# A change to a kernel

A Trainium2 kernel in raw Bass. Each change is traced through the code before it is run; then its result is given, and at the end why.

## The inputs

From the reference program:

~~~python
kernel_name = 'mk_adj_ffn_d1_adj_r2_495cfe'
_drawn_inputs = setup_inputs
def setup_inputs(seed: int=0):
    np.random.seed(seed)
    _w = jnp.asarray
    def _rec_inputs():
        import jax
        import jax.numpy as jnp
        _gk = jax.random.key(seed)
        x = 4.136e-05 + 0.9999 * jax.random.normal(jax.random.fold_in(_gk, 1), (2048, 256), jnp.float32)
        _a = jax.random.bernoulli(jax.random.fold_in(_gk, 2), 0.00195312, (2048, 2048))
        _a = jnp.logical_or(_a, jnp.swapaxes(_a, -1, -2))
        _af = _a.astype(jnp.float32)
        adj = _af
        return (x, adj)
    x, adj = _rec_inputs()
    def _L0_gnn_setup():
        import jax, jax.numpy as jnp
        import numpy as np
        N = 8192
        D_IN = 256
        D_OUT = 256
        AVG_DEG = 32.0
        key = jax.random.key(seed)
        k1, k2, k3, k4 = jax.random.split(key, 4)
        p = AVG_DEG / N
        adjacency = (jax.random.uniform(k1, (N, N)) < p).astype(jnp.float32)
        adjacency = jnp.maximum(adjacency, adjacency.T)
        node_degree = jnp.sum(adjacency, axis=1, keepdims=True) + 1.0
        x = jax.random.normal(k2, (N, D_IN), dtype=jnp.float32)
        W = jax.random.normal(k3, (D_IN, D_OUT), dtype=jnp.float32) * (1.0 / np.sqrt(D_IN))
        b = jax.random.normal(k4, (D_OUT,), dtype=jnp.float32) * 0.01
        return {'x': x, 'adjacency': adjacency, 'node_degree': node_degree, 'W': W, 'b': b}
    _L0_gnn_all = _L0_gnn_setup()
    _L0_gnn_in = {k: v for k, v in _L0_gnn_all.items() if k in ('W', 'b')}
    del _L0_gnn_all
    def _L0_ffn_setup():
        import jax, jax.numpy as jnp
        import numpy as np
        E = 8
        K = 1
        D = 256
        I = 1024
        B, T = (2, 1024)
        key = jax.random.key(seed)
        ks = jax.random.split(key, 7)
        s = 0.02
        x = jax.random.normal(ks[0], (B, T, D), jnp.float32)
        gate_w = jax.random.normal(ks[1], (E, D), jnp.float32) * s
        w1 = jax.random.normal(ks[2], (E, I, D), jnp.float32) * s
        w2 = jax.random.normal(ks[3], (E, D, I), jnp.float32) * s
        w3 = jax.random.normal(ks[4], (E, I, D), jnp.float32) * s
        sw1 = jax.random.normal(ks[5], (I, D), jnp.float32) * s
        sw2 = jax.random.normal(ks[6], (D, I), jnp.float32) * s
        return {'x': x, 'gate_w': gate_w, 'w1': w1, 'w2': w2, 'w3': w3, 'sw1': sw1, 'sw2': sw2}
    _L0_ffn_all = _L0_ffn_setup()
    _L0_ffn_in = {k: v for k, v in _L0_ffn_all.items() if k in ('gate_w', 'w1', 'w2', 'w3', 'sw1', 'sw2')}
    del _L0_ffn_all
    return {'x': x, 'adj': adj, 'L0_gnn_W': _L0_gnn_in['W'], 'L0_gnn_b': _L0_gnn_in['b'], 'L0_ffn_gate_w': _L0_ffn_in['gate_w'], 'L0_ffn_w1': _L0_ffn_in['w1'], 'L0_ffn_w2': _L0_ffn_in['w2'], 'L0_ffn_w3': _L0_ffn_in['w3'], 'L0_ffn_sw1': _L0_ffn_in['sw1'], 'L0_ffn_sw2': _L0_ffn_in['sw2']}
def setup_inputs(seed=0):
    import zlib
    import numpy as np
    out = dict(_drawn_inputs(seed))
    spreads = {}
    factors = {'L0_gnn_b': 8.0}
    for name, (base, spread) in spreads.items():
        noise = np.random.default_rng([zlib.crc32(name.encode()), seed]).standard_normal(out[name].shape)
        drawn = base * np.exp(spread * noise) if base else spread * noise
        out[name] = jnp.asarray(drawn.astype(out[name].dtype))
    for name, factor in factors.items():
        out[name] = (out[name] * factor).astype(out[name].dtype)
    return out
~~~

## The kernel

This version passes the check below. Parts that the changes do not touch are left out, as marked.

~~~python
from contextlib import ExitStack
import concourse.bass as bass
from concourse import mybir
F32 = mybir.dt.float32
F32R = mybir.dt.float32r
BF16 = mybir.dt.bfloat16
I32 = mybir.dt.int32
U32 = mybir.dt.uint32
ALU = mybir.AluOpType
ACT = mybir.ActivationFunctionType
AX_X = mybir.AxisListType.X
P = 128
BANK = 512
EPS = 1e-5
def gnn_moe(nc, x_in, adj_t, w_in, b_in, gate_t, experts, sw1_t, sw2_t, out):
    N, D = x_in.shape
    E = gate_t.shape[1]
    I = sw1_t.shape[1]
    NT = N // P
    KD = D // P
    NI = I // P
    QT = BANK // P
    NQ = NT // QT
    CJ = 2
    NC = NT // CJ
    RAW = 4
    TURN = NT - 4
    AR = 4
    HALF = 2 * P
# ... lines 30 to 48 left out
    def place(name, shape, dtype, at=None):
# ... lines 50 to 58 left out
    resid = place("resid", [P, NT, D], F32)
    y_at = [top[0]]
    rows = place("rows", [P, NT, ROW], F32)
    norm = rows[:, :, 0:D]
# ... lines 63 to 66 left out
    gel = place("gel", [P, 2, HALF], F32)
# ... lines 68 to 74 left out
    ident_r = place("ident_r", [P, P], F32R)
    ones = place("ones", [P, P], BF16)
    before = place("before", [P, P], BF16)
    gate_r = place("gate_r", [P, KD, 2 * E], F32R)
    gate_out = place("gate_out", [P, BANK], F32)
# ... lines 80 to 89 left out
    deg = place("deg", [P, QT], F32)
    dinv2 = place("dinv2", [P, QT], F32)
# ... lines 92 to 97 left out
    rank_base = place("rank_base", [P, E], F32)
# ... lines 99 to 121 left out
    sw2_r = place("sw2_r", [P, NI, 2, D], F32R)
    sil = place("sil", [P, I], F32, sw_at)
    hid = place("hid", [P, I], F32, sw_at)
    hidT_hi = place("hidT_hi", [P, NI, P], F32R, sw_at)
    hidT_lo = place("hidT_lo", [P, NI, P], F32R, sw_at)
# ... lines 127 to 130 left out
    zz = place("zz", [P, NT, 2, D], F32R, front)
    araw = place("araw", [P, RAW, CJ, BANK], F32, front)
    a_hi = place("a_hi", [P, AR, BANK], F32R, front)
    a_lo = place("a_lo", [P, AR, BANK], F32R, front)
    sw1_raw = place("sw1_raw", [P, KD, I], F32, front)
    sw2_raw = place("sw2_raw", [P, NI, D], F32, front)
# ... lines 137 to 141 left out
    xnT_hi = place("xnT_hi", [P, 2, KD, P], F32R, front)
    xnT_lo = place("xnT_lo", [P, 2, KD, P], F32R, front)
    agg = place("agg", [P, QT, D], F32, agg_at)
# ... lines 145 to 151 stand in the diff
    FIRST_ROWS = 3
# ... lines 153 to 164 stand in the diff
        bias_loaded = sem("bias_loaded")
        w_loaded = sem("w_loaded")
        shared_loaded = sem("shared_loaded")
        gate_loaded = sem("gate_loaded")
        adj_loaded = [sem(f"adj_loaded{r}") for r in range(RAW)]
# ... lines 170 to 174 left out
        dve_self = sem("dve_self")
# ... lines 176 to 185 left out
        bias_added = sem("bias_added")
        adj_hi_ok = sem("adj_hi_ok")
        adj_lo_ok = sem("adj_lo_ok")
        adj_counted = sem("adj_counted")
        agg_tile = sem("agg_tile")
        agg_sum = sem("agg_sum")
        deg_ps = sem("deg_ps")
        dinv_ok = sem("dinv_ok")
        agg_copied = sem("agg_copied")
        agg_free = sem("agg_free")
        xfT_ps = sem("xfT_ps")
        xfT_hi_ok = sem("xfT_hi_ok")
        xfT_lo_ok = sem("xfT_lo_ok")
        gate_ps = sem("gate_ps")
        gate_copied = sem("gate_copied")
        logit_ps = sem("logit_ps")
        logit_ok = sem("logit_ok")
        sh_ps = sem("sh_ps")
        sh_gelu = sem("sh_gelu")
        sh_hi = sem("sh_hi")
        sh_lo = sem("sh_lo")
        sh_used = sem("sh_used")
# ... lines 208 to 213 stand in the diff
        pos_ok = sem("pos_ok")
        counted = sem("counted")
        scattered = sem("scattered")
# ... lines 217 to 231 left out
        steps_done = sem("steps_done")
        y_copied = sem("y_copied")
        y_ok = sem("y_ok")
# ... lines 235 to 242 stand in the diff
            if isinstance(s, int) and s == 0:
                return bank[1][:, 0:D]
# ... lines 245 to 252 stand in the diff
            def rows_of_x(g):
                sp.dma_start(resid[:, g * QT:(g + 1) * QT, :],
                             x_in[g * QT * P:(g + 1) * QT * P, :].rearrange("(t p) d -> p t d", p=P)
                             ).then_inc(x_loaded[g], 16)
            def chunk(q, c, n):
                if n is not None:
                    sp.wait_ge(adj_lo_ok, (n - RAW + 1) * CJ)
                    sp.wait_ge(adj_counted, (n - RAW + 1) * CJ)
                src = adj_t[c * CJ * P:(c + 1) * CJ * P, bass.ds(q * BANK, BANK)]
                sp.dma_start(araw[:, c % RAW, :, :], src.rearrange("(j p) i -> p j i", p=P)
                             ).then_inc(adj_loaded[c % RAW], 16)
            rows_of_x(0)
            for c in range(NC):
                if c + 1 < NQ:
                    rows_of_x(c + 1)
                chunk(0, c, c if c >= RAW else None)
            with sp.Fori(1, NQ) as q:
                for c in range(NC):
                    chunk(q, c, q * NC + c)
            def rows_of_out(t):
                if t == 0:
                    sp.wait_ge(sh_free, 2 * 2 * NQ)
                sp.dma_start(out[t * P:(t + 1) * P, :], resid[:, t, :]).then_inc(x2_stored, 16)
# ... lines 276 to 299 left out
        def _(pool):
            selfs = [0]
            def then_wait(ins):
                selfs[0] += 1
                ins.then_inc(pool_self, 1)
# ... lines 305 to 332 left out
            def adj_low(u, n):
                pool.wait_ge(adj_hi_ok, n + 1)
                pool.tensor_tensor(a_lo[:, u % AR, :], araw[:, u // CJ, u % CJ, :],
                                   a_hi[:, u % AR, :].bitcast(F32), ALU.subtract).then_inc(adj_lo_ok, 1)
            def first_lows():
                pool.wait_ge(bias_loaded, 16)
                for t in range(NT):
                    adj_low(t % (RAW * CJ), t)
                    pool.wait_ge(z_copied, t + 1)
                    pool.tensor_tensor(norm[:, t, :], norm[:, t, :], bias[:], ALU.add).then_inc(bias_added, 1)
# ... lines 343 to 362 left out
            def low(e, slot, c, first=False):
# ... lines 364 to 373 left out
            def expert(e, slot, last=None, ahead=None, next_at=EC - 3):
                for c in range(EC):
# ... lines 376 to 383 left out
                    if c == next_at and ahead is not None:
                        pool.wait_ge(xsT_ps, ahead)
                        if static:
                            low(e, slot, c)
# ... lines 388 to 391 left out
                    low(e, slot, c)
            def scatter(q, first, last):
                pool.wait_ge(pos_ok, q + 1)
                for t in range(q * QT + first, q * QT + last):
# ... lines 396 to 399 left out
            adj_lows(1, 0, AR)
            for q in range(1, NQ):
                adj_lows(q, AR, NT)
                if q >= 2:
                    scatter(q - 2, 0, QT)
                if q < NQ - 1:
                    shared_lows((q - 1) * 2 * NI, NI)
                    for j in range(AR):
# ... lines 408 to 414 stand in the diff
            shared_lows(LAST + 8, 2)
            pool.wait_ge(ln_ready, 2 * NT)
            for h in range(3):
                expert_high(1, 1, h)
            for i in range(QT):
                scatter(2, i, i + 1)
                shared_lows(LAST + 10 + 2 * i, 2)
            for i in range(QT):
                scatter(3, i, i + 1)
                shared_lows(LAST + 18 + 2 * i, 2)
            pool.wait_ge(elo_ok, MORE)
            for c in range(MORE, EC):
                low(0, 0, c, True)
# ... lines 428 to 435 left out
            for s in range(STEPS):
                pool.wait_ge(token_ok, s + 1)
                pool.wait_ge(y_ok, s + 1)
                pool.indirect_dma_start(out=out, out_offset=bass.IndirectOffsetOnAxis(ap=row_token[:, s:s + 1], axis=0),
                                        in_=y_rows[:, s, :], in_offset=None, bounds_check=NT * P - 1,
                                        oob_is_err=False, compute_op=ALU.add).then_inc(out_stored, 16)
        @block.scalar
        def _(act):
# ... lines 444 to 451 left out
            def xn_high(t):
# ... lines 453 to 455 left out
                act.activation(xnT_hi[:, t % 2], bank[4 + t % 2][:, 0:D].rearrange("p (k n) -> p k n", k=KD),
                               ACT.Copy).then_inc(xnT_hi_ok, 1)
            def z_high(t):
                act.wait_ge(z_ps, t + 1)
                act.activation(zz[:, t, 0, :], bank[6 + t % 2][:, 0:D], ACT.Copy).then_inc(z_hi_ok, 1)
                act.activation(norm[:, t, :], bank[6 + t % 2][:, 0:D], ACT.Copy).then_inc(z_copied, 1)
            def adj_high(u, loads, used):
# ... lines 463 to 465 left out
                act.activation(a_hi[:, u % AR, :], araw[:, u // CJ, u % CJ, :], ACT.Copy).then_inc(adj_hi_ok, 1)
# ... lines 467 to 470 left out
            act.activation(ident_r[:], ident[:], ACT.Copy).then_inc(split_hi, 1)
            act.wait_ge(w_loaded, 16)
            act.activation(w_hi[:], w_raw[:], ACT.Copy).then_inc(split_hi, 1)
            xn_high(0)
            LATER = (6, 9)
            for t in range(NT):
# ... lines 477 to 480 left out
                adj_high(t % (RAW * CJ), t // (RAW * CJ) + 1, t - AR + 1 if t >= AR else None)
# ... lines 482 to 485 left out
                elif t == LATER[1]:
                    act.dma_start(sw2_raw[:], sw2_t.rearrange("(k p) n -> p k n", p=P)).then_inc(shared_loaded, 16)
            def adj_highs(q, first, last):
                for j in range(first, last):
                    n = q * NT + j
                    adj_high(n % (RAW * CJ), n // (RAW * CJ) + 1, n - AR + 1)
# ... lines 492 to 498 stand in the diff
            def xfT_highs(q):
                for b in range(2):
                    act.wait_ge(xfT_ps, 2 * q + b + 1)
                    act.activation(two_tiles(xfT_hi, q, b),
                                   xf_bank(q, b)[:, :].rearrange("p (t k n) -> p t k n", t=2, k=KD),
                                   ACT.Copy).then_inc(xfT_hi_ok, 1)
            def shared_blocks(first, n):
                def one(u, m, early):
# ... lines 507 to 513 stand in the diff
                    act.activation(gel_hi[:, u, :], gel[:, u, :], ACT.Copy).then_inc(sh_hi, 1)
                skip = 2 if first == 0 else 0
                for m in range(skip):
                    one(m, m, True)
                if n - skip == 2:
                    for u in range(2):
                        one(u, first + skip + u, False)
                else:
                    with act.Fori(0, (n - skip) // 2) as m:
                        for u in range(2):
                            one(u, m * 2 + (first + skip + u), False)
            def split_shared():
                act.wait_ge(gate_loaded, 16)
                act.wait_ge(dve_consts, 1)
                act.activation(gate_r[:, :, 0:E], gate_raw[:], ACT.Copy).then_inc(split_hi, 1)
                act.wait_ge(shared_loaded, 32)
                act.activation(sw1_hi[:], sw1_raw[:], ACT.Copy).then_inc(split_hi, 1)
                act.activation(sw2_r[:, :, 0, :], sw2_raw[:], ACT.Copy).then_inc(split_hi, 1)
            adj_highs(1, 0, AR)
            copy_sums(0)
            for q in range(1, NQ):
                if q == 1:
                    split_shared()
                adj_highs(q, AR, TURN)
                stds(NQ + q - 1)
                adj_highs(q, TURN, TURN + AR - 1)
                xfT_highs(q - 1)
                adj_highs(q, TURN + AR - 1, NT)
                copy_sums(q)
                load_table(ACT.Gelu)
# ... lines 544 to 546 left out
                if q < NQ - 1:
                    shared_blocks((q - 1) * 2 * NI, NI // 2)
                    tanh_of_z(q - 1)
                    shared_blocks((q - 1) * 2 * NI + NI // 2, NI // 2)
                    for j in range(AR):
                        adj_highs(q + 1, j, j + 1)
                        shared_blocks((q - 1) * 2 * NI + NI + j * NI // AR, NI // AR)
            shared_blocks(LAST, STD_AT)
            stds(2 * NQ - 1)
            tanh_of_z(NQ - 2)
            shared_blocks(LAST + STD_AT, XF_AT - STD_AT)
# ... lines 558 to 564 stand in the diff
            def rows_high(n):
                act.wait_ge(xsT_ps, n)
                act.activation(xsT_hi[:], xsT_in(n - 1).rearrange("p (k n) -> p k n", k=KD), ACT.Copy
                               ).then_inc(xsT_hi_ok, 1)
            def silus(s):
                for h in range(IH):
                    act.wait_ge(up_ps, s * IH + (h + 1))
                    act.activation(sil[:, h * BANK:(h + 1) * BANK], bank[h][:, :], ACT.Silu).then_inc(silu_ok, 1)
            def y_copy(s):
                act.wait_ge(steps_done, s + 2)
                act.activation(y_rows[:, bass.ds(s, 1), :].rearrange("p a d -> p (a d)"), bank[6][:, 0:D],
                               ACT.Copy).then_inc(y_copied, 1)
            def hid_highs(s):
                for h in range(IH):
                    act.wait_ge(hidT_ps, s * IH + (h + 1))
                    act.activation(hidT_hi[:, h * 4:(h + 1) * 4, :],
                                   bank[4 + h][:, :].rearrange("p (k n) -> p k n", n=P), ACT.Copy
                                   ).then_inc(hidT_hi_ok, 1)
            def step(s, u):
                if not isinstance(s, int) or s + 2 < STEPS:
# ... lines 585 to 587 left out
                if not isinstance(s, int) or s + 1 < STEPS:
# ... lines 589 to 605 left out
        def _(dve):
            selfs = [0]
            def chained(ins):
                selfs[0] += 1
                ins.then_inc(dve_self, 1)
            def settle():
                dve.wait_ge(dve_self, selfs[0])
# ... lines 613 to 623 left out
            def normalize(k, tiles_of, first=0, last=QT):
# ... lines 625 to 628 left out
                for i, t in list(enumerate(tiles_of))[first:last]:
                    dve.tensor_scalar(norm[:, t, :], resid[:, t, :], mv[:, i, 0:1], rstd[:, i:i + 1],
                                      ALU.subtract, ALU.mult).then_inc(ln_ready, 1)
# ... lines 632 to 642 left out
            def count_chunk(q, r, loads, n, first):
                dve.wait_ge(adj_loaded[r], loads * 16)
                into = count[:, q % 2, :, :]
                if first:
                    dve.tensor_scalar(into, araw[:, r, :, :], 0.0, None, ALU.not_equal).then_inc(adj_counted, CJ)
                else:
                    dve.wait_ge(adj_counted, n * CJ)
                    dve.scalar_tensor_tensor(into, araw[:, r, :, :], 0.0, into, ALU.not_equal, ALU.add
                                             ).then_inc(adj_counted, CJ)
# ... lines 652 to 658 left out
            for t in range(NT):
# ... lines 660 to 667 left out
                elif g < NQ:
# ... lines 669 to 672 left out
                if t % CJ == CJ - 1:
                    c = t // CJ
                    count_chunk(0, c % RAW, c // RAW + 1, c, c == 0)
            def split_shared():
                dve.wait_ge(split_hi, 3)
                dve.tensor_tensor(gate_r[:, :, E:2 * E], gate_raw[:], gate_r[:, :, 0:E].bitcast(F32),
# ... lines 679 to 684 left out
            def count_chunks(q, first, last):
                for c in range(first, last):
                    n = q * NC + c
# ... lines 688 to 713 stand in the diff
                    dve.tensor_tensor(two_tiles(xfT_lo, q, b),
                                      xf_bank(q, b)[:, :].rearrange("p (t k n) -> p t k n", t=2, k=KD),
                                      two_tiles(xfT_hi, q, b).bitcast(F32),
# ... lines 717 to 726 stand in the diff
                settle()
                dve.tensor_tensor(at, part(0), at, ALU.add).then_inc(logit_ok, 1)
            def add_shared(hq):
                dve.wait_ge(sh_used, (hq + 1) * NI)
                for k in range(2):
                    chained(dve.tensor_tensor(resid[:, hq * 2 + k, :], shared_bank(hq, k)[:, 0:D],
                                              resid[:, hq * 2 + k, :], ALU.add))
                settle()
                for k in range(2):
                    dve.tensor_tensor(resid[:, hq * 2 + k, :], shared_bank(hq, k)[:, D:2 * D],
                                      resid[:, hq * 2 + k, :], ALU.add).then_inc(sh_free, 1)
            def step(ins):
                chained(ins)
                settle()
# ... lines 741 to 744 left out
            def choose(q):
                at = logit[:, q * QT:(q + 1) * QT, :]
                less = e_less[:, 0:QT, :]
                dve.wait_ge(logit_ok, q + 1)
                step(dve.tensor_reduce(top1[:], at, AX_X, ALU.max))
                step(dve.tensor_tensor(hot[:], at, over_e(top1[:]), ALU.is_equal))
                step(dve.tensor_tensor(r_a[:], hot[:], less, ALU.mult))
                step(dve.tensor_reduce(choice[:], r_a[:], AX_X, ALU.min))
# ... lines 753 to 763 stand in the diff
                step(dve.tensor_scalar(weight[:, 2, :], weight[:, 1, :], -1.0, 1.0, ALU.mult, ALU.add))
                step(dve.reciprocal(weight[:, 2, :], weight[:, 2, :]))
                step(dve.scalar_tensor_tensor(weight[:, 2, :], weight[:, 1, :], 1.0, weight[:, 2, :],
                                              ALU.add, ALU.mult))
# ... lines 768 to 775 stand in the diff
                count_chunks(q, 0, RAW)
                if q > 1:
                    dve.wait_ge(ln_ready, NT + (q - 1) * QT)
                variances(group(q - 1))
# ... lines 780 to 801 stand in the diff
            def low_chunk(c):
                if c * ECW in EP:
                    dve.wait_ge(ehi_first[EP.index(c * ECW)], 16)
# ... lines 805 to 808 left out
            for c in range(EARLY):
                low_chunk(c)
            copy_gate(NQ - 1)
# ... lines 812 to 817 stand in the diff
            step(dve.tensor_tensor(counts[:], rank_base[:], first_row[:], ALU.subtract))
            step(dve.tensor_tensor(r_e[:], counts[:].rearrange("p (e a) -> p e a", a=1).to_broadcast([P, E, NT]),
                                   k128[:], ALU.is_gt))
            step(dve.tensor_reduce(tiles[:], r_e[:], AX_X, ALU.add))
            step(dve.tensor_scalar(tiles[:], tiles[:], 1.0, None, ALU.max))
            step(dve.tensor_tensor(r_e[:, :, 0:E], per_e(tiles[:], E), upto[:], ALU.mult))
            step(dve.tensor_reduce(ends[:], r_e[:, :, 0:E], AX_X, ALU.add))
            step(dve.tensor_tensor(r_s[:], per_e(ends[:], STEPS), s_iota[:], ALU.is_le))
            step(dve.tensor_reduce(step_f[:], r_s[:], AX_X, ALU.add))
            step(dve.tensor_scalar(step_i[:], step_f[:], float(E - 1), None, ALU.min))
            step(dve.tensor_scalar(step_slot[:], step_i[:], 1, None, ALU.bitwise_and))
            step(dve.tensor_scalar(step_f[:], step_f[:], float(E - 1), float(EC), ALU.min, ALU.mult))
            step(dve.tensor_scalar(step_chunks[:], step_f[:], float(EUP), None, ALU.add))
            step(dve.tensor_scalar(end_i[:], ends[:], 1.0, None, ALU.add))
            step(dve.tensor_scalar(gap[:], tiles[:], float(-P), float(REGION), ALU.mult, ALU.add))
            step(dve.tensor_tensor(r_s[:], r_s[:], per_e(gap[:], STEPS), ALU.mult))
            step(dve.tensor_reduce(step_f[:], r_s[:], AX_X, ALU.add))
            step(dve.tensor_tensor(step_f[:], step_f[:], step_at[:], ALU.add))
# ... lines 836 to 844 left out
            dve.wait_ge(sh_used, LAST + DVE_AT)
# ... lines 846 to 867 left out
            def y_add(s):
                dve.wait_ge(y_copied, s + 1)
                y = y_rows[:, bass.ds(s, 1), :].rearrange("p a d -> p (a d)")
                dve.tensor_tensor(y, bank[6][:, D:2 * D], y, ALU.add).then_inc(y_ok, 1)
# ... lines 872 to 888 left out
        def _(pe):
            def transposes(into, source):
                for k in range(KD):
                    ins = pe.transpose(into[:, k * P:(k + 1) * P], source[:, k * P:(k + 1) * P], ident[:])
                return ins
            def keep_clock_up(n):
                for _ in range(n):
                    pe.transpose(bank[0][:, 0:P], ident[:], ident[:])
            def xn_transpose(t):
# ... lines 898 to 900 left out
                transposes(bank[4 + t % 2], norm[:, t, :]).then_inc(xnT_ps, 1)
            def z_tile(t):
# ... lines 903 to 907 left out
                for k in range(KD):
                    for a, w in ((xnT_hi, w_hi), (xnT_lo, w_hi), (xnT_hi, w_lo)):
                        ins = pe.matmul(bank[6 + t % 2][:, 0:D], a[:, t % 2, k, :], w[:, k, :],
# ... lines 911 to 939 stand in the diff
            keep_clock_up(20)
            xn_transpose(0)
            pe.wait_ge(split_lo, 1)
            for t in range(NT):
                if t + 1 < NT:
                    xn_transpose(t + 1)
# ... lines 946 to 973 stand in the diff
                    ins = transposes(xf_bank(q, it // 2)[:, (it % 2) * D:(it % 2 + 1) * D], norm[:, t, :])
                    if it % 2:
                        ins.then_inc(xfT_ps, 1)
            def gate(q):
                if 0 < q < NQ - 1:
                    pe.wait_ge(sh_free, 2 * q * 2)
                pe.wait_ge(xfT_lo_ok, 2 * q + 2)
# ... lines 981 to 994 stand in the diff
                hq, ib = m // NI, m % NI
# ... lines 996 to 1019 stand in the diff
                              sw2_r[:, ib, :, :].rearrange("p h d -> p (h d)"), start=ib == 0, stop=False)
                    ins = pe.matmul(shared_bank(hq, k)[:, 0:D], gel_lo[:, m % 2, k * P:(k + 1) * P],
                                    sw2_r[:, ib, 0, :], start=False, stop=ib == NI - 1)
                ins.then_inc(sh_used, 1)
            def shared(first, n, between={}, to_end=True):
                for m in range(first, first + n + (2 if to_end else 0)):
                    if m - first in between:
                        between[m - first]()
                    if m < first + n:
                        shared_up(m)
                    if m >= first + 2:
                        shared_down(m - 2)
            def ranks(q):
                pe.wait_ge(hot_ok, q + 1)
                for it in range(QT):
                    into = rank_in(q, it * E, E)
                    pe.matmul(into, before[:], hot_b[:, q * QT + it, :], start=True, stop=it == 0)
                    for t in range(it):
                        pe.matmul(into, ones[:], hot_b[:, q * QT + t, :], start=False, stop=t == it - 1)
                for t in range(QT):
                    ins = pe.matmul(rank_in(q, QT * E, E), ones[:], hot_b[:, q * QT + t, :],
                                    start=t == 0, stop=t == QT - 1)
                ins.then_inc(rank_ps, 1)
# ... lines 1043 to 1058 stand in the diff
                chunks = pe.value_load(step_chunks[0:1, bass.ds(s, 1)], min_val=EUP, max_val=E * EC)
                slot = pe.value_load(step_slot[0:1, bass.ds(s, 1)], min_val=0, max_val=1)
                pe.wait_ge(elo_ok, chunks)
                pe.wait_ge(xsT_lo_ok, s + 1)
                for h in range(IH):
                    if not isinstance(s, int) or s > 0:
                        pe.wait_ge(hid_ok, s * IH + (h - 1))
                    for w in range(2):
                        n = 0
                        for k in range(KD):
                            at = (w * KD + k) * I + h * BANK
                            for a, part in ((xsT_hi, 0), (xsT_lo, 0), (xsT_hi, 1)):
                                ins = pe.matmul(bank[2 * w + h][:, :], a[:, k, :],
                                                ering[:, bass.ds(slot, 1), part, at:at + BANK].rearrange(
# ... lines 1073 to 1075 left out
                    ins.then_inc(up_ps, 1)
            def hid_transposes(s):
                for h in range(IH):
                    pe.wait_ge(hid_ok, s * IH + (h + 1))
                    if h == 1 and isinstance(s, int) and s == 0:
                        pe.wait_ge(xsT_lo_ok, 2)
                    for k in range(NI // IH):
                        ins = pe.transpose(bank[4 + h][:, k * P:(k + 1) * P],
                                           hid[:, h * BANK + k * P:h * BANK + (k + 1) * P], ident[:])
                    ins.then_inc(hidT_ps, 1)
            def down(s):
# ... lines 1087 to 1091 left out
                for k in range(NI):
                    if k % (NI // IH) == 0:
                        pe.wait_ge(hidT_lo_ok, s * IH + (k // (NI // IH) + 1))
                    w2 = ering[:, bass.ds(slot, 1), :, W2AT + k * D:W2AT + (k + 1) * D].rearrange("p a h n -> p (a h) n")
                    pe.matmul(bank[6][:, :], hidT_hi[:, k, :], w2, start=k == 0, stop=False)
                    ins = pe.matmul(bank[6][:, 0:D], hidT_lo[:, k, :],
# ... lines 1098 to 1100 left out
                ins.then_inc(steps_done, 1)
            pe.wait_ge(routed, 1)
            pe.wait_ge(sh_free, 2 * (2 * NQ - 1))
# ... lines 1104 to 1106 left out
            pe.transpose(bank[4][:, 0:P], ident[:], ident[:]).then_inc(steps_done, 1)
            rows_transpose(1, 1, 1)
            hid_transposes(0)
            def one_step(s, u, loads):
                up(s)
                if u == 1:
                    pe.wait_ge(sh_free, 2 * 2 * NQ)
                if loads is not None:
                    rows_transpose(s + 1, (u + 1) % XR, loads)
                else:
                    pe.transpose(bank[7][:, 0:P], ident[:], ident[:]).then_inc(xsT_ps, 1)
# ... lines 1118 to 1153 left out
~~~

## The check

Each version is built for the chip and then run in the instruction-level simulator with its race detector on. The run must end, and the outputs must be finite and agree with the reference within bounds. A version can fail by a data race, a semaphore race, a deadlock, NaN or inf, wrong values, a read of memory that it has not written, or a refusal by the build. The simulator fills memory that was never written with NaN and refuses most reads of bytes that still belong to an earlier tile.

## Change 1, to the kernel above

~~~diff
--- before.py
+++ after.py
@@ -145,7 +145,7 @@
     count = place("count", [P, 2, CJ, BANK], BF16, front)
     assert front[0] <= top[0], (front[0], top[0])
     LAST = (NQ - 2) * 2 * NI
-    EARLY_RANKS_AT, STD_AT, THIRD_RANKS_AT, XF_AT, GATE_AT, RANKS_AT = 5, 8, 9, 10, 13, 16
+    EARLY_RANKS_AT, STD_AT, THIRD_RANKS_AT, XF_AT, GATE_AT, RANKS_AT = 9, 8, 7, 10, 13, 16
     LATE_TANH_AT = 16
     DVE_AT = 26
     EARLY, MORE = 4, 8
@@ -153,12 +153,28 @@
     STORE_FROM = 2 * EC + ER
     with ExitStack() as ctx:
         bank = [ctx.enter_context(nc.psum_tensor(f"bank{i}", [P, BANK], F32)) for i in range(8)]
+        def acc(q, it):
+            return bank[(4 if q % 2 else 0) + it]
+        def other(q):
+            return 0 if q % 2 else 4
         def xf_bank(q, b):
-            return bank[(0 if q == NQ - 1 else 4) + b]
-        def logit_bank(q, b):
-            return bank[(0 if q == NQ - 1 else 6) + b]
+            return bank[other(q + 1) + b]
+        def gate_bank(q):
+            return bank[4 if q == NQ - 1 else other(q + 1) + 2]
+        def logit_in(q):
+            return bank[(4, 0, 7, 5)[q]][:, 0:QT * 2 * E]
+        def rank_in(q, first, n):
+            at = QT * 2 * E + first
+            return bank[(4, 0, 7, 5)[q]][:, at:at + n]
+        def degree_in(q):
+            return bank[other(q) + (3 if q > 0 else 1)][:, 0:QT]
+        def up_bank(m):
+            stage = min(m // (2 * NI), NQ - 2)
+            return bank[(4 if m >= (2 * NQ - 1) * NI else other(stage + 1)) + m % 2]
         def shared_bank(hq, k):
-            return bank[(6 if hq % 2 else 2) + k]
+            if hq % 2:
+                return acc(min(hq // 2 + 1, NQ - 1), 2 + k)
+            return bank[other(min(hq // 2, NQ - 2) + 1) + 2 + k]
         def sem(name):
             return ctx.enter_context(nc.semaphore(name))
         x_loaded = [sem(f"x_loaded{g}") for g in range(NQ)]
@@ -208,6 +224,7 @@
         sh_free = sem("sh_free")
         hot_ok = sem("hot_ok")
         rank_ps = sem("rank_ps")
+        rank_read = sem("rank_read")
         routed = sem("routed")
         z_top_ok = sem("z_top_ok")
         tanh_ok = sem("tanh_ok")
@@ -235,8 +252,6 @@
         token_ok = sem("token_ok")
         x2_stored = sem("x2_stored")
         out_stored = sem("out_stored")
-        def acc(it):
-            return bank[it]
         def two_tiles(xfT, q, b):
             return xfT[:, q % 2, :, b * HALF:(b + 1) * HALF].rearrange("p k (t n) -> p t k n", t=2)
         def xsT_in(s):
@@ -245,8 +260,6 @@
             if isinstance(s, int) and s == 1:
                 return bank[5][:, HALF:HALF + D]
             return bank[7][:, 0:D]
-        def rank_in(q, first, n):
-            return bank[0 if q == NQ - 1 else 6][:, first:first + n]
         block = ctx.enter_context(nc.Block())
         @block.sync
         def _(sp):
@@ -408,7 +421,8 @@
                         adj_lows(q + 1, j, j + 1)
                         shared_lows((q - 1) * 2 * NI + NI + j * NI // AR, NI // AR)
             shared_lows(LAST, 2)
-            pool.wait_ge(agg_free, NT)
+            pool.wait_ge(agg_sum, NQ)
+            pool.wait_ge(adj_counted, NQ * NT)
             for h in range(3):
                 expert_high(0, 0, h, ehi_first)
                 shared_lows(LAST + 2 + 2 * h, 2)
@@ -492,7 +506,7 @@
             def copy_sums(q):
                 act.wait_ge(agg_sum, q + 1)
                 for it in range(QT):
-                    act.activation(agg[:, it, :], acc(it)[:, 0:D], ACT.Copy).then_inc(agg_copied, 1)
+                    act.activation(agg[:, it, :], acc(q, it)[:, 0:D], ACT.Copy).then_inc(agg_copied, 1)
             def tanh_of_z(q):
                 act.wait_ge(z_top_ok, q + 1)
                 act.activation(weight[:, 1, :], weight[:, 0, :], ACT.Tanh, scale=0.5).then_inc(tanh_ok, 1)
@@ -507,7 +521,7 @@
                     act.wait_ge(sh_ps, m + 1)
                     if not early:
                         act.wait_ge(sh_lo, m - 1)
-                    act.activation(gel[:, u, :], bank[4 + u][:, 0:HALF], ACT.Gelu).then_inc(sh_gelu, 1)
+                    act.activation(gel[:, u, :], up_bank(first + u)[:, 0:HALF], ACT.Gelu).then_inc(sh_gelu, 1)
                     act.wait_ge(sh_gelu, m + 1)
                     if not early:
                         act.wait_ge(sh_used, m - 1)
@@ -558,7 +572,8 @@
             xfT_highs(NQ - 1)
             shared_blocks(LAST + XF_AT, LATE_TANH_AT - XF_AT)
             tanh_of_z(NQ - 1)
-            shared_blocks(LAST + LATE_TANH_AT, 4 * NI - LATE_TANH_AT - 2)
+            shared_blocks(LAST + LATE_TANH_AT, 3 * NI - LATE_TANH_AT)
+            shared_blocks(LAST + 3 * NI, NI - 2)
             def load_rows(s, u):
                 row = act.value_load(step_row[0:1, bass.ds(s, 1)], min_val=0, max_val=SPARE)
                 act.dma_start(xs[:, u, :], sorted_x[bass.ds(row, P), :]).then_inc(xs_loaded[u], 16)
@@ -688,26 +703,27 @@
                     count_chunk(q, c % RAW, n // RAW + 1, n, c == 0)
             def inverse_degree(q):
                 dve.wait_ge(deg_ps, q + 1)
-                chained(dve.tensor_scalar(deg[:], bank[5][:, 0:QT], 1.0, None, ALU.max))
+                chained(dve.tensor_scalar(deg[:], degree_in(q), 1.0, None, ALU.max))
                 settle()
                 dve.reciprocal(dinv2[:], deg[:]).then_inc(dinv_ok, 1)
-            def sum_halves(q):
-                for it in range(QT):
-                    dve.wait_ge(agg_copied, q * QT + it + 1)
-                    dve.tensor_tensor(agg[:, it, :], acc(it)[:, D:2 * D], agg[:, it, :], ALU.add
-                                      ).then_inc(agg_free, 1)
-            def finish_gnn(q):
-                dve.wait_ge(agg_free, (q + 1) * QT)
+            def first_products(q):
                 dve.wait_ge(dinv_ok, q + 1)
                 dve.wait_ge(bias_added, (q + 1) * QT)
                 for it, t in enumerate(group(q)):
-                    chained(dve.scalar_tensor_tensor(agg[:, it, :], agg[:, it, :], dinv2[:, it:it + 1],
-                                                     norm[:, t, :], ALU.mult, ALU.add))
+                    dve.wait_ge(agg_copied, q * QT + it + 1)
+                    low = acc(q, it)[:, D:2 * D]
+                    chained(dve.scalar_tensor_tensor(low, low, dinv2[:, it:it + 1], norm[:, t, :], ALU.mult, ALU.add))
+            def finish_gnn(q):
+                settle()
+                for it in range(QT):
+                    low = acc(q, it)[:, D:2 * D]
+                    chained(dve.scalar_tensor_tensor(low, agg[:, it, :], dinv2[:, it:it + 1], low,
+                                                     ALU.mult, ALU.add))
                 settle()
                 for it, t in enumerate(group(q)):
-                    chained(dve.scalar_tensor_tensor(resid[:, t, :], agg[:, it, :], 0.0, resid[:, t, :],
-                                                     ALU.max, ALU.add))
-                settle()
+                    dve.scalar_tensor_tensor(resid[:, t, :], acc(q, it)[:, D:2 * D], 0.0, resid[:, t, :],
+                                             ALU.max, ALU.add).then_inc(agg_free, 1)
+                dve.wait_ge(agg_free, (q + 1) * QT)
             def xfT_lows(q):
                 for b in range(2):
                     dve.wait_ge(xfT_hi_ok, 2 * q + b + 1)
@@ -717,10 +733,10 @@
                                       ALU.subtract).then_inc(xfT_lo_ok, 1)
             def copy_gate(q):
                 dve.wait_ge(gate_ps, q + 1)
-                dve.tensor_copy(gate_out[0:2 * E, :], logit_bank(q, 0)[0:2 * E, :]).then_inc(gate_copied, 1)
+                dve.tensor_copy(gate_out[0:2 * E, :], gate_bank(q)[0:2 * E, :]).then_inc(gate_copied, 1)
             def logits(q):
                 def part(w):
-                    return logit_bank(q, 1)[:, 0:QT * 2 * E].rearrange("p (t n) -> p t n", t=QT)[:, :, w * E:(w + 1) * E]
+                    return logit_in(q).rearrange("p (t n) -> p t n", t=QT)[:, :, w * E:(w + 1) * E]
                 at = logit[:, q * QT:(q + 1) * QT, :]
                 dve.wait_ge(logit_ps, q + 1)
                 chained(dve.tensor_copy(at, part(1)))
@@ -753,11 +769,13 @@
                 step(dve.tensor_tensor(hot[:], less, over_e(choice[:]), ALU.is_equal))
                 dve.tensor_copy(hot_b[:, q * QT:(q + 1) * QT, :], hot[:]).then_inc(hot_ok, 1)
                 dve.tensor_tensor(weight[:, 0, :], top1[:], top1[:], ALU.subtract).then_inc(z_top_ok, 1)
-            def place_rows(q):
+            def read_ranks(q):
                 dve.wait_ge(rank_ps, q + 1)
                 step(dve.tensor_tensor(r_a[:], rank_in(q, 0, QT * E).rearrange("p (t e) -> p t e", e=E),
                                        per_e(rank_base[:], QT), ALU.add))
-                chained(dve.tensor_tensor(rank_base[:], rank_in(q, QT * E, E), rank_base[:], ALU.add))
+                dve.tensor_tensor(rank_base[:], rank_in(q, QT * E, E), rank_base[:], ALU.add).then_inc(rank_read, 1)
+            def place_rows(q):
+                dve.wait_ge(rank_read, q + 1)
                 step(dve.tensor_tensor(r_a[:], r_a[:], hot[:], ALU.mult))
                 chained(dve.tensor_reduce(pos_f[:], r_a[:], AX_X, ALU.add))
                 dve.wait_ge(tanh_ok, q + 1)
@@ -768,8 +786,8 @@
                 step(dve.reciprocal(weight[:, 1, :], weight[:, 2, :]))
                 step(dve.tensor_tensor(rows[:, q * QT:(q + 1) * QT, D + 1], weight[:, 1, :], weight[:, 2, :], ALU.mult))
                 dve.tensor_copy(pos[:, q * QT:(q + 1) * QT], pos_f[:]).then_inc(pos_ok, 1)
-            sum_halves(0)
             inverse_degree(0)
+            first_products(0)
             finish_gnn(0)
             dve.wait_ge(consts, 11)
             for q in range(1, NQ):
@@ -780,22 +798,24 @@
                 if q == 1:
                     split_shared()
                 normalize(NQ + q - 1, group(q - 1))
+                count_chunks(q, RAW, NC - 2)
                 xfT_lows(q - 1)
-                count_chunks(q, RAW, NC)
-                sum_halves(q)
+                count_chunks(q, NC - 2, NC)
+                inverse_degree(q)
+                first_products(q)
                 copy_gate(q - 1)
-                inverse_degree(q)
+                finish_gnn(q)
                 logits(q - 1)
                 if q < NQ - 1:
                     choose(q - 1)
-                finish_gnn(q)
-                if q < NQ - 1:
+                    read_ranks(q - 1)
                     place_rows(q - 1)
                     add_shared(2 * (q - 1))
                     add_shared(2 * (q - 1) + 1)
             dve.wait_ge(ln_ready, NT + (NQ - 1) * QT)
+            choose(NQ - 2)
             variances(group(NQ - 1))
-            choose(NQ - 2)
+            read_ranks(NQ - 2)
             normalize(2 * NQ - 1, group(NQ - 1))
             place_rows(NQ - 2)
             xfT_lows(NQ - 1)
@@ -812,6 +832,7 @@
             logits(NQ - 1)
             choose(NQ - 1)
             add_shared(2 * (NQ - 2))
+            read_ranks(NQ - 1)
             place_rows(NQ - 1)
             settle()
             dve.tensor_copy(fill_row[:], rank_base[:]).then_inc(counted, 1)
@@ -911,29 +932,31 @@
                                         start=n == 0, stop=n == 3 * KD - 1)
                         n += 1
                 ins.then_inc(z_ps, 1)
-            def agg_part(j, s, n, first=False):
+            def agg_part(q, j, s, n, first=False):
                 pe.wait_ge(adj_lo_ok, n + 1)
                 zt = zz[:, bass.ds(j, 1), :, :].rearrange("p a h d -> p (a h d)")
                 for it in range(QT):
-                    if first and not (isinstance(n, int) and n == 0):
-                        pe.wait_ge(agg_free, n // NT * QT - QT + it + 1)
-                    if first and it == 2 and n >= 2 * NT:
-                        pe.wait_ge(sh_free, (2 * (n // NT - 2) + 1) * 2)
-                    pe.matmul(acc(it)[:, :], a_hi[:, s, it * P:(it + 1) * P], zt,
+                    if first and q == 1 and it == 1:
+                        pe.wait_ge(dinv_ok, 1)
+                    if first and q >= 2 and it == 0:
+                        pe.wait_ge(agg_free, (q - 1) * QT)
+                    if first and q >= 2 and it == 2:
+                        pe.wait_ge(sh_free, (2 * (q - 2) + 1) * 2)
+                    pe.matmul(acc(q, it)[:, :], a_hi[:, s, it * P:(it + 1) * P], zt,
                               start=first, stop=False)
-                    ins = pe.matmul(acc(it)[:, 0:D], a_lo[:, s, it * P:(it + 1) * P], zt[:, 0:D],
+                    ins = pe.matmul(acc(q, it)[:, 0:D], a_lo[:, s, it * P:(it + 1) * P], zt[:, 0:D],
                                     start=False, stop=False)
                 ins.then_inc(agg_tile, 1)
             def agg_end(q):
                 for it in range(QT):
-                    ins = pe.matmul(acc(it)[:, :], ident_r[:], zz[:, q * QT + it, :, :].rearrange("p h d -> p (h d)"),
+                    ins = pe.matmul(acc(q, it)[:, :], ident_r[:], zz[:, q * QT + it, :, :].rearrange("p h d -> p (h d)"),
                                     start=False, stop=True)
                 ins.then_inc(agg_sum, 1)
             def degrees(q):
                 pe.wait_ge(adj_counted, (q + 1) * NT)
                 for it in range(QT):
                     for j in range(CJ):
-                        ins = pe.matmul(bank[5][:, it:it + 1], count[:, q % 2, j, it * P:(it + 1) * P],
+                        ins = pe.matmul(degree_in(q)[:, it:it + 1], count[:, q % 2, j, it * P:(it + 1) * P],
                                         ones[:, 0:1], start=j == 0, stop=j == CJ - 1)
                 ins.then_inc(deg_ps, 1)
             pe.wait_ge(consts, 4)
@@ -946,28 +969,31 @@
                 z_tile(t)
                 if t >= 2:
                     pe.wait_ge(z_ok, t - 1)
-                    agg_part(t - 2, (t - 2) % AR, t - 2, t == 2)
+                    agg_part(0, t - 2, (t - 2) % AR, t - 2, t == 2)
             for t in range(NT - 2, NT):
                 pe.wait_ge(z_ok, t + 1)
-                agg_part(t, t % AR, t)
+                agg_part(0, t, t % AR, t)
+            degrees(0)
             pe.wait_ge(z_copied, NT)
             agg_end(0)
-            degrees(0)
             def agg_quarter(q):
                 for u in range(AR):
-                    agg_part(u, u, q * NT + u, u == 0)
+                    agg_part(q, u, u, q * NT + u, u == 0)
                 with pe.Fori(1, TURN // AR) as c:
                     for u in range(AR):
-                        agg_part(c * AR + u, u, c * AR + (q * NT + u))
+                        agg_part(q, c * AR + u, u, c * AR + (q * NT + u))
                 xf_transposes(q - 1)
                 for j in range(TURN, NT):
-                    agg_part(j, j % AR, q * NT + j)
+                    agg_part(q, j, j % AR, q * NT + j)
+                pe.wait_ge(xfT_lo_ok, 2 * q)
+                if q > 1:
+                    pe.wait_ge(sh_free, 4 * (q - 1))
+                degrees(q)
                 agg_end(q)
             def xf_transposes(q):
-                if q == NQ - 1:
-                    pe.wait_ge(agg_free, NT)
-                elif q > 0:
-                    pe.wait_ge(sh_gelu, 2 * q * NI)
+                pe.wait_ge(agg_free, (q + 1) * QT)
+                if 0 < q < NQ - 1:
+                    pe.wait_ge(pos_ok, q)
                 for it in range(QT):
                     t = q * QT + it
                     pe.wait_ge(ln_ready, NT + t + 1)
@@ -981,14 +1007,15 @@
                 n = 0
                 for k in range(KD):
                     for a in (xfT_hi, xfT_lo):
-                        ins = pe.matmul(logit_bank(q, 0)[0:2 * E, :], gate_r[:, k, :], a[:, q % 2, k, :],
+                        ins = pe.matmul(gate_bank(q)[0:2 * E, :], gate_r[:, k, :], a[:, q % 2, k, :],
                                         start=n == 0, stop=n == 2 * KD - 1)
                         n += 1
                 ins.then_inc(gate_ps, 1)
             def gate_back(q):
                 pe.wait_ge(gate_copied, q + 1)
+                pe.wait_ge(agg_free, min(q + 2, NQ) * QT)
                 for it in range(QT):
-                    ins = pe.transpose(logit_bank(q, 1)[:, it * 2 * E:(it + 1) * 2 * E],
+                    ins = pe.transpose(logit_in(q)[:, it * 2 * E:(it + 1) * 2 * E],
                                        gate_out[0:2 * E, it * P:(it + 1) * P], ident[0:2 * E, 0:2 * E])
                 ins.then_inc(logit_ps, 1)
             def shared_up(m):
@@ -996,24 +1023,28 @@
                 q, half = hq // 2, hq % 2
                 if m >= 2:
                     pe.wait_ge(sh_gelu, m - 1)
+                if m == (2 * NQ - 1) * NI:
+                    pe.wait_ge(pos_ok, NQ)
                 n = 0
                 for k in range(KD):
                     for w, a in ((sw1_hi, xfT_hi), (sw1_hi, xfT_lo), (sw1_lo, xfT_hi)):
-                        ins = pe.matmul(bank[4 + m % 2][:, 0:HALF], w[:, k, ib * P:(ib + 1) * P],
+                        ins = pe.matmul(up_bank(m)[:, 0:HALF], w[:, k, ib * P:(ib + 1) * P],
                                         a[:, q % 2, k, half * HALF:(half + 1) * HALF],
                                         start=n == 0, stop=n == 3 * KD - 1)
                         n += 1
                 ins.then_inc(sh_ps, 1)
             def shared_down(m):
                 hq, ib = m // NI, m % NI
-                if ib == 0:
-                    if hq % 2:
-                        pe.wait_ge(logit_ok, min(hq // 2 + 1, NQ - 1))
-                        pe.wait_ge(pos_ok, min(hq // 2 + 1, NQ - 1))
-                    else:
-                        pe.wait_ge(agg_free, QT * min(hq // 2 + 2, NQ))
-                    if hq >= 2:
+                if ib == 0 and hq % 2:
+                    pe.wait_ge(agg_free, QT * min(hq // 2 + 2, NQ))
+                    pe.wait_ge(rank_read, min(hq // 2 + 1, NQ - 1))
+                    if hq == 2 * NQ - 1:
                         pe.wait_ge(sh_free, (hq - 1) * 2)
+                elif ib == 0:
+                    pe.wait_ge(gate_copied, min(hq // 2 + 1, NQ - 1))
+                    pe.wait_ge(dinv_ok, min(hq // 2 + 2, NQ))
+                    if hq > 0:
+                        pe.wait_ge(sh_free, (hq if hq < 2 * (NQ - 1) else hq - 1) * 2)
                 pe.wait_ge(sh_lo, m + 1)
                 for k in range(2):
                     pe.matmul(shared_bank(hq, k)[:, :], gel_hi[:, m % 2, k * P:(k + 1) * P],
@@ -1043,16 +1074,13 @@
             def rows_transpose(s, u, loads):
                 pe.wait_ge(xs_loaded[u], loads * 16)
                 transposes(xsT_in(s), xs[:, u, 0:D]).then_inc(xsT_ps, 1)
-            def degrees_read(q):
-                return lambda: pe.wait_ge(dinv_ok, q + 1)
             for q in range(1, NQ):
                 agg_quarter(q)
                 pe.wait_ge(split_lo, 4)
                 gate(q - 1)
-                degrees(q)
                 if q < NQ - 1:
-                    shared((q - 1) * 2 * NI, 2 * NI, {1: degrees_read(q), 3: lambda: gate_back(q - 1), EARLY_RANKS_AT: lambda: ranks(q - 1)})
-            shared(LAST, 4 * NI, {1: degrees_read(NQ - 1), 3: lambda: gate_back(NQ - 2), THIRD_RANKS_AT: lambda: ranks(NQ - 2),
+                    shared((q - 1) * 2 * NI, 2 * NI, {6: lambda: gate_back(q - 1), EARLY_RANKS_AT: lambda: ranks(q - 1)})
+            shared(LAST, 4 * NI, {5: lambda: gate_back(NQ - 2), THIRD_RANKS_AT: lambda: ranks(NQ - 2),
                                   XF_AT: lambda: xf_transposes(NQ - 1), GATE_AT: lambda: gate(NQ - 1), GATE_AT + 1: lambda: gate_back(NQ - 1),
                                   RANKS_AT: lambda: ranks(NQ - 1), 4 * NI - 1: lambda: rows_transpose(0, 0, 1)}, False)
             def up(s):
~~~

### Trace

1. The hunks in order.
- The `*_AT` constants move the ranks: EARLY 5 to 9, THIRD 9 to 7.
- Bank map: `acc(q, it)` becomes banks 0-3 for even q and 4-7 for odd q. `xf_bank`, `gate_bank`, `logit_in`, `rank_in`, `degree_in`, `up_bank` and `shared_bank` are remapped.
- New semaphore `rank_read`; the old `acc` and `rank_in` go.
- Pool: `agg_free, NT` becomes `agg_sum, NQ` plus `adj_counted, NQ * NT`.
- ACT: `copy_sums` and the Gelu take the new banks; the block run splits at 3*NI.
- DVE: `sum_halves` goes; `first_products`, `read_ranks` and a new order come; `finish_gnn` is rewritten.
- PE: new waits in `agg_part`, `agg_quarter`, `xf_transposes`, `gate_back`, `shared_up` and `shared_down`; `degrees` moves and `degrees_read` goes.

2. Banks by hand, with NT=16, QT=4, NQ=4, NI=8, LAST=32.
- xf: q0 and q2 in 0,1; q1 and q3 in 4,5.
- gate: 2, 6, 2, 4. logit and rank: 4, 0, 7, 5. degree: 5, 3, 7, 3.
- up: m 0-15 in 0,1; 16-31 in 4,5; 32-55 in 0,1; 56-63 in 4,5.
- shared hq 0..7 start at: 2, 6, 6, 2, 2, 6, 2, 6.
- Ranks end at column 64+32+8=104, inside a bank.

3. Quarter 0 to 1. Is bank 5 free for `degrees(0)`? Its last use is transpose 15, whose split `z_tile(15)` consumes; the wait lines inside `z_tile` are left out, but the matmul needs both halves. Quarter 1 then starts bank 4, and bank 5 only after `pe.wait_ge(dinv_ok, 1)`, which follows the settled read of `degree_in(0)`. Banks 6,7 were read by the z copies; `z_ok` 16 and `z_copied` 16 were awaited. No overlap here.

4. `first_products(0)`: `low` is in PSUM, `dinv2` a pointer scalar, `norm` in SBUF, output fp32 PSUM. That is one PSUM tensor input, as the Trainium skill's PSUM page demands, and a 4-byte write. In `finish_gnn`, `agg` is SBUF and only `low` is PSUM. ACT reads columns 0:D of the same bank; the DVE waits `agg_copied, q * QT + it + 1` first, so no collision. Same-engine read-after-write is covered by `settle()` between the passes, and `agg_free` is awaited before `resid` is used. `has_written` is no concern, as later users open with a start.

5. Does ACT overwrite `agg` while the DVE still reads it? `copy_sums(q+1)` waits `agg_sum, q + 2`; PE raises that after `xf_transposes(q)`, which waits `agg_free, (q + 1) * QT`, raised after the pass that read `agg` settled. Closed.

6. Quarter 1 on PE. `xf_transposes(0)` writes 0,1 after `agg_free` 4. `degrees(1)` writes bank 3, covered by the same wait; `gate(0)` writes 2. `shared_up(0)` writes 0 after `xfT_lo_ok` 2. `shared_down(0)` writes 2,3 after `gate_copied` 1 and `dinv_ok` 2, so gate and degree reads are over. `gate_back(0)` writes 4 after `agg_free` 8. hq1 writes 6,7 after `agg_free` 8.

7. Could moving `gate_back` to trip 6 lock with ACT? ACT does blocks 0-3, then `tanh_of_z(0)` waits for `choose(0)`, hence for `gate_back(0)`. Trip 5 needs `sh_gelu` 4, met by blocks 0-3, and `sh_lo` 4 for `shared_down(3)`, met. Trip 6 runs `gate_back` before `shared_up(6)`, which would need gelu 5. So it is reached just in time. Ranks at trip 9 wait `hot_ok`; `shared_down(8)` at trip 10 waits `rank_read` 1, raised by `read_ranks(0)`, which needs no tanh. No cycle.

8. Counts against transposes. ACT splits tiles to 30 (`agg_tile` 27), then waits for xf; PE stops after tile 27, giving `agg_tile` 28. Chunk 13 needs `adj_counted` 20, and `count_chunks(1, 0, RAW)` has given 24, so chunks up to 15 load. The DVE counts to NC-2, splits xf, counts the last two, and `degrees(1)` gets 32. `inverse_degree(1)` follows. All reachable.

9. Quarter 2, banks 0-3. The weak-looking `agg_free` 4 must also cover up blocks 14,15 in 0,1: `shared_down(15)` waited `sh_lo` 16, which follows their Gelu. Banks 2,3 wait `sh_free` 2, hq0's add. `xf_transposes(1)` in 4,5 waits `pos_ok` 1, behind the rank 0 read. `degrees(2)` in 7 waits `sh_free` 4, so hq1 is out. gate(1) in 6 likewise. hq2 in 6,7 waits `gate_copied` 2, `dinv_ok` 3, `sh_free` 4. Logit 1 in bank 0 waits `agg_free` 12; hq3 in 2,3 too.

10. Quarter 3, banks 4-7: up 16-31 are read by `sh_lo` 32; 6,7 wait `sh_free` 6 (hq2). xf(2) waits `pos_ok` 2; degree 3 and gate(2) wait `sh_free` 8 (hq3). hq4 waits 8 as well.

11. The tail. Logit 2 and rank 2 use 7; hq5 waits `rank_read` 3. ACT blocks 32-39 precede `stds(7)`, which needs `variances`, which needs `choose(2)`, which needs `gate_back(2)` at trip 5; trip 7 issues ranks(2) and up 39. Trip 10's xf waits for normalization, whose stds ACT can reach. hq6 in 2,3 waits `sh_free` 10, hq4's add, whose `sh_used` 40 comes at trip 9.

12. Up 56 moves to bank 4. xf 3, gate 3, logit 3 and rank 3 occupied 4,5; `pe.wait_ge(pos_ok, NQ)` follows all those reads. Can `pos_ok` 4 arrive before trip 24? It needs ranks at trip 16 and `tanh_of_z(3)` after block 47: yes. Pool's `scatter(3, ...)` waits for it only after lows to 49. ACT reads `up_bank(first + u)`: 48-55 give 0,1 and 56-61 give 4,5, matching PE. The call for the last two blocks is left out. `rows_transpose(0, 0, 1)` takes bank 1 at trip 31, after `shared_up(62)` waited `sh_gelu` 61, past block 55.

13. Pool's weaker wait: `agg_sum` 4 ends PE reads of `zz`, `a_hi`, `a_lo` and `count` (degrees now precede `agg_end`); `adj_counted` 64 ends DVE reads of `araw`. The old wait came before the old `finish_gnn` finished with `agg`, so it did not protect `agg` either. The writes of `expert_high` are left out.

14. `r_a`, `hot` and `rank_base` across the split: `choose(2)` precedes `read_ranks(2)`; `variances` and `normalize` name neither `r_a` nor `hot` in the printed lines; `place_rows` waits `rank_read` before the next reader. Values are the same sum regrouped: low*dinv+norm, then high*dinv.

15. No printed line leaves a fault. The riskiest new access is up 56 into bank 4, closed by `pe.wait_ge(pos_ok, NQ)`; next is `gate_back` at trip 6, which holds with no trip to spare. Residual risk is in left-out lines. The forecast is a pass.

Verdict before the run: it passes the check (chance of passing: 86 in 100).

### Result

The version passed the check. It also gave the right result on a Trainium2 chip.

## Why change 1 passed

A near version failed with a data race:

~~~text
PsumBankConflict: PSUM bank conflict (core 0): DVE READ(bank0) and the earlier Activation READ(bank0) both use PSUM bank 0, partitions 0-31, and nothing orders them: the earlier instruction is Activation instruction #81 and engine DVE is only synchronized with Activation instructions through #76.
Prior Instruction I-1593 : ACT Activation wait:S[agg_sum]>=1 out=[dt.float32@agg_127_set:[[1024, 128], [1, 256]]] in=[dt.float32@bank0_set:[[512, 128], [1, 256]], 0, 1, 0] func=ActivationFunctionType.Copy  update:S[agg_copied]++1
[cut]
~~~

From that version to this one (the hunks that bear on the fault; 12 others are left out):

~~~diff
--- before.py
+++ after.py
@@ -709,7 +709,7 @@
             def first_products(q):
                 dve.wait_ge(dinv_ok, q + 1)
-                dve.wait_ge(agg_sum, q + 1)
                 dve.wait_ge(bias_added, (q + 1) * QT)
                 for it, t in enumerate(group(q)):
+                    dve.wait_ge(agg_copied, q * QT + it + 1)
                     low = acc(q, it)[:, D:2 * D]
                     chained(dve.scalar_tensor_tensor(low, low, dinv2[:, it:it + 1], norm[:, t, :], ALU.mult, ALU.add))
@@ -718,5 +718,4 @@
                 for it in range(QT):
                     low = acc(q, it)[:, D:2 * D]
-                    dve.wait_ge(agg_copied, q * QT + it + 1)
                     chained(dve.scalar_tensor_tensor(low, agg[:, it, :], dinv2[:, it:it + 1], low,
                                                      ALU.mult, ALU.add))
~~~

The easiest break is in `first_products`. ACT copies columns 0:D of each `acc(q, it)` while the DVE combines columns D:2D of the same bank, and without a further wait both could run once `agg_sum` rises. The columns are disjoint, but the Trainium skill's PSUM page states the deciding rule: two engines must not access one bank and quadrant at once, reads against reads included. The line that orders them is `dve.wait_ge(agg_copied, q * QT + it + 1)`, placed before `low` is touched.

The near version waited there for `agg_sum, q + 1` in its place and put the `agg_copied` wait in `finish_gnn`, after the first pass had already read `low`. Its message names a DVE read of bank0 against ACT's I-1593, which waits `S[agg_sum]>=1` and copies bank0 to `agg_127_set`. That is `copy_sums(0)` at tile 0. The DVE instruction is cut from the message; in the printed order the first DVE read of bank0 after `agg_sum` reaches 1 is the first product of quarter 0, which in the near version stands before the `agg_copied` wait. The DVE was synchronized with ACT only through #76, short of #81, which fits the missing wait.

The second pass needs no `agg_copied` wait of its own, because the first pass has already waited for all four copies. The other bank reuses rest on separate waits, among them `rank_read`, `pos_ok`, `agg_free`, `sh_free` and `dinv_ok`. The near run stopped earlier and shows nothing about those; no run of a version lacking only one of them is shown here.

The trace in hindsight. The forecast was right. Step 4 decided it: it set ACT's copy and the DVE's product in one bank and closed the pair with the `agg_copied` wait, the line whose absence there fits the near message. The bank lists in step 2, the trip counts in steps 7 and 11 and the semaphore values in steps 8 to 12 recount as written. Step 15 called up 56 in bank 4 the riskiest access, while the fault shown lay at the place step 4 had closed. Step 3 leaned on the left-out waits of `z_tile`, step 12 on the left-out call for the last two blocks, step 13 on the left-out writes of `expert_high`. The pass found no fault in those places in simulation.

To carry over. When a DVE instruction moves from an SBUF copy to the PSUM accumulator itself, check that it waits for the other engine's read of that bank, not only for the matmul that filled it; disjoint columns and two reads still collide.
